# Layer-normalised masked graph attention with residuals and a feed-forward output stage

A Trainium2 kernel in raw Bass, and a series of changes to it. Each change is traced through the code, then its result is given.

The first block walks eight groups of 512 tokens in two alternating buffer halves: the vector and gpsimd engines normalise, the tensor engine transposes and projects queries, the scalar engine copies high parts, and values and queries are stored to DRAM. The second block runs 256 score tiles, eight query blocks of 32 key tiles, with an adjacency bias, a running maximum, exponentials that trail the scores by `LAG - AHEAD` steps and weighted sums that trail them by `LAG`. The third block reloads those results with their coefficients, adds the residual and carries the tokens through the later layers to the output. Within a block the engines are ordered by counting semaphores: an instruction that another one depends on, or the last of a batch of them, increments one, and each DMA has added 16 once it is complete.

## The inputs

The reference program's inputs, by name, type and shape:

~~~text
x: float32 [4096, 256]
adj: bool [4096, 4096]
L0_gnn_masked_x: float32 [4096, 256]
L0_gnn_Wlq: float32 [256, 256]
L0_gnn_Wlk: float32 [256, 256]
L0_gnn_Wlv: float32 [256, 256]
L0_gnn_blv: float32 [256]
L0_gnn_Wgq: float32 [256, 256]
L0_gnn_Wgk: float32 [256, 256]
L0_gnn_Wgv: float32 [256, 256]
L0_gnn_bgv: float32 [256]
L0_gnn_Wes: float32 [256, 1]
L0_gnn_Wev: float32 [256, 256]
L0_gnn_bev: float32 [256]
L0_ffn_ln_g: float32 [256]
L0_ffn_ln_b: float32 [256]
L0_ffn_attn_w: float32 [256, 256]
L0_ffn_attn_b: float32 [256]
L0_ffn_gate_w: float32 [8, 256]
L0_ffn_fc1_w: float32 [8, 1024, 256]
L0_ffn_fc1_b: float32 [8, 1024]
L0_ffn_fc2_w: float32 [8, 256, 1024]
L0_ffn_fc2_b: float32 [8, 256]
L0_ffn_next_w: float32 [256, 256]
L0_ffn_next_b: float32 [256]
~~~

## The kernel

This version passes the check below. Parts that the changes do not touch are left out, as marked.

~~~python
import concourse.bass as bass
from concourse import mybir
from contextlib import ExitStack
fp32 = mybir.dt.float32
fp32r = mybir.dt.float32r
uint8 = mybir.dt.uint8
ALU = mybir.AluOpType
ACT = mybir.ActivationFunctionType
AX = mybir.AxisListType
N, D, E, HID = 4096, 256, 8, 1024
P = 128
KD = D // P
NT = N // P
CH = 512
TG = CH // P
NG = N // CH
HB = HID // P
RUN = 2 * P
SCALE = 1.0 / 16.0
MASKED = -1.0e9 / SCALE
EPS = 1e-5
WLV, WEV, WATT, WNEXT = range(4)
BLOCKS = E
KT = NT
TILES = BLOCKS * KT
LEAD = 5
LAG = KT + LEAD
SLOTS = 38
AHEAD = 2
LASTS = KT - 1
VRING = 3
def wait(engine, semaphore, value):
    if isinstance(value, int) and value <= 0:
        return
    engine.wait_ge(semaphore, value)
# ... lines 36 to 42 left out
def gnn_moe_kernel(nc, x, mx, mxT, adj, wlqT, wlkT, wgkT, wgqT, wgv, bgv, wes, wlv, blv, wev, bev,
                   ln_g, ln_b, attn_wT, attn_b, next_wT, next_b, b1, b2, wffn, out):
    def scratch(name, shape, dt=fp32):
        return nc.dram_tensor(name, shape, dt, kind="Internal").ap()
# ... lines 47 to 55 left out
    with ctx:
        def sb(name, shape, dt=fp32):
            return ctx.enter_context(nc.sbuf_tensor(name, shape, dt))
# ... lines 59 to 72 left out
        def ps(stack, name, shape=(P, CH)):
            return stack.enter_context(nc.psum_tensor(name, list(shape), fp32))
        def sem(name):
            return ctx.enter_context(nc.semaphore(name))
        settled = {}
        def settle(engine):
            if engine.engine not in settled:
                settled[engine.engine] = sem(f"settled_{len(settled)}")
            engine.sem_inc(settled[engine.engine], 1)
        def is_tile(t, which):
            return isinstance(t, int) and t == which
# ... lines 84 to 92 left out
        SLOT = CH * 4
# ... lines 94 to 105 left out
        early_end = rings_at + 7 * SLOT + 2 * 2 * SLOT + 2 * SLOT
        q_at = early_end
        q_raw = rings("q_raw", [P, 2, KD, CH])
        q_lo = nc.alloc_sbuf_tensor_at("q_lo", [P, 2, KD, CH], fp32r, offset=q_at)
        q_hi = rings("q_hi", [P, 2, KD, CH], fp32r)
        v_in = rings("v_in", [P, VRING, 2, 2 * D], fp32r)
        adj8 = rings("adj8", [P, 2, 4 * CH], uint8)
        bias = rings("bias", [P, 2, CH])
        mxt = rings("mxt", [P, D])
        dotted = rings("dotted", [P, 2, D])
        extras = rings("extras", [P, 2, 2, TG])
        extra_top = rings("extra_top", [P, 2, TG])
        top = rings("top", [P, 2, TG])
        extra_gap = rings("extra_gap", [P, 2, TG])
        extra_exp = rings("extra_exp", [P, 2, 2, TG])
        coefs = rings("coefs", [P, 6, TG])
        den, extra_sum, local_top = coefs[:, 3], coefs[:, 4], coefs[:, 5]
        TAIL = SLOTS - 9
        tail = region(slots_at + TAIL * SLOT, rings_at)
        w_all = nc.alloc_sbuf_tensor_at("w_all", [P, 4, KD, D], fp32, offset=slots_at + TAIL * SLOT)
        w_low = tail("w_low", [P, 4, KD, D], fp32r)
        w_high = tail("w_high", [P, 4, KD, D], fp32r)
        gv_b = tail("gv_b", [P, D])
        attc_b = tail("attc_b", [P, D])
        a = region(slots_at, slots_at + TAIL * SLOT)
        xg = a("xg", [P, 2, TG, D])
# ... lines 132 to 164 left out
        row_ps = ps(pa, "row_ps")
        attc_ps = ps(pa, "attc_ps")
        x_in = [sem(f"x_in{i}") for i in range(2)]
        mg_in = [sem(f"mg_in{i}") for i in range(2)]
        wq_loaded, wg_loaded, w_loaded, rows_loaded, wlv_loaded = (
            sem(n) for n in ("wq_loaded", "wg_loaded", "w_loaded", "rows_loaded", "wlv_loaded"))
        ident_ready, consts_ready, ones_ready = sem("ident_ready"), sem("consts_ready"), sem("ones_ready")
        stats_done, mv_ready, veps_ready, rstd_ready, ln_ready = (
            sem(n) for n in ("stats_done", "mv_ready", "veps_ready", "rstd_ready", "ln_ready"))
        vhi_ready, vlo_ready, tr_done, thi_ready, tlo_ready = (
            sem(n) for n in ("vhi_ready", "vlo_ready", "tr_done", "thi_ready", "tlo_ready"))
        mhi_ready, mlo_ready, mlo_0_ready, q_done, q_copied, q_stored = (
            sem(n) for n in ("mhi_ready", "mlo_ready", "mlo_0_ready", "q_done", "q_copied", "q_stored"))
        qw_done, qw_ready, qwhi_ready, qwlo_ready, gw_done, gw_ready = (
            sem(n) for n in ("qw_done", "qw_ready", "qwhi_ready", "qwlo_ready", "gw_done", "gw_ready"))
        xtotal_ready, xbar_ready, xbar_added, xbar_fixed, lnb_ready, rows_done, attc_done, attg_ready = (
            sem(n) for n in ("xtotal_ready", "xbar_ready", "xbar_added", "xbar_fixed", "lnb_ready", "rows_done",
                             "attc_done", "attg_ready"))
        wlv_ready, whi_ready, wlo_ready, w_stored, row_ready, rows_stored = (
            sem(n) for n in ("wlv_ready", "whi_ready", "wlo_ready", "w_stored", "row_ready", "rows_stored"))
        v_stored = [sem(f"v_stored{i}") for i in range(2)]
        q_loaded = [sem(f"q_loaded{i}") for i in range(2)]
        adj_in = [sem(f"adj_in{i}") for i in range(2)]
        v_loaded = [sem(f"v_loaded{i}") for i in range(VRING)]
        mx_loaded, qhi_ready, qlo_ready = sem("mx_loaded"), sem("qhi_ready"), sem("qlo_ready")
        def load_queries(sp, n):
            sp.dma_start(q_raw[:, n % 2], q_dram[n]).then_inc(q_loaded[n % 2], 16)
        def load_adjacency(sp, g):
            sp.dma_start(adj8[:, g % 2], adj[g // (KT // 4), g % (KT // 4)]).then_inc(adj_in[g % 2], 16)
        def load_values(sp, i):
            sp.dma_start(v_in[:, i % VRING].bitcast(fp32),
                         v_dram[2 * i % KT:2 * i % KT + 2].rearrange("t p c -> p t c")).then_inc(v_loaded[i % VRING], 16)
        def load_masked_rows(sp, n, j):
            row = j // 2 * (N // 2) + n * RUN + j % 2 * P
            sp.dma_start(mxt[:, :], mx[row:row + P]).then_inc(mx_loaded, 16)
        def groups(eng, group):
            for g in range(2):
                group(g, g % 2)
            with eng.Fori(1, NG // 2 - 1) as h:
                for pp in range(2):
                    group(2 * h + pp, pp, h=h)
            for g in range(NG - 2, NG):
                group(g, g % 2)
        def is_group(g, *which):
            return isinstance(g, int) and g in which
        with nc.Block() as block:
            @block.sync
            def _(sp):
                def load_x(g, pp):
                    sp.dma_start(xg[:, pp], x[bass.ds(g * CH, CH)].rearrange("(t p) d -> p t d", p=P)).then_inc(x_in[pp], 16)
                def load_masked(g, pp):
                    for m in range(2):
                        sp.dma_start(mg_raw[:, pp, :, m * RUN:(m + 1) * RUN],
                                     mxT[:, bass.ds(m * (N // 2) + g * RUN, RUN)].rearrange("(k p) q -> p k q", p=P)).then_inc(mg_in[pp], 16)
                load_x(0, 0)
                for n, w in enumerate((wlqT, wlkT)):
# ... lines 221 to 230 left out
                def group(g, pp, h=None):
                    if not is_group(g, NG - 2, NG - 1):
                        sp.wait_ge(ln_ready, g + 1)
                        settle(sp)
                        load_x(g + 2, pp)
                    if is_group(g, 0):
                        sp.wait_ge(qw_done, 1)
                        for n, w in enumerate((wgkT, wgqT)):
                            sp.dma_start(wq_in[:, n], kblocks(w)).then_inc(wg_loaded, 16)
                    if not is_group(g, NG - 2, NG - 1):
                        sp.wait_ge(q_done, 2 * g + 2)
                        settle(sp)
                        load_masked(g + 2, pp)
                    if is_group(g, NG - 2):
                        sp.dma_start(wgv_in[:, :, :], kblocks(wgv)).then_inc(wg_loaded, 16)
                        for dst, row in ((gv_b, bgv), (attc_b, attn_b), (wes_b, wes)):
                            sp.dma_start(dst[:, :], row.partition_broadcast(P)).then_inc(rows_loaded, 16)
                        load_adjacency(sp, 0)
                        load_adjacency(sp, 1)
                        sp.wait_ge(q_stored, 32 * (NG - 2))
                        load_queries(sp, 0)
                        load_queries(sp, 1)
                        load_masked_rows(sp, 0, 0)
                    sp.wait_ge(q_copied, 2 * g + 2)
                    settle(sp)
                    for k in range(KD):
                        sp.dma_start(q_dram[bass.ds(g, 1), :, k, :].rearrange("t p q -> p (t q)"), q_out[:, k, :]).then_inc(q_stored, 16)
                groups(sp, group)
            @block.gpsimd
            def _(pool):
                nc.gpsimd.memset(mhalf[:, :], -0.5).then_inc(consts_ready, 1)
                nc.gpsimd.memset(ones[:, :], 1.0).then_inc(consts_ready, 1)
                nc.gpsimd.memset(share[:, :], 1.0 / N).then_inc(consts_ready, 1)
                nc.gpsimd.memset(ident[:, :], 0.0).then_inc(ident_ready, 1)
                pool.wait_ge(ident_ready, 1)
                nc.gpsimd.affine_select(out=ident[:, :], in_=ident[:, :], compare_op=ALU.not_equal, fill=1.0, base=0,
                                        pattern=[[-1, P]], channel_multiplier=1).then_inc(ident_ready, 1)
                pool.wait_ge(consts_ready, 3)
                def reciprocal_deviation(g, pp):
                    pool.wait_ge(mv_ready, 4 * g + 4)
                    settle(pool)
                    nc.gpsimd.tensor_scalar(veps[:, :], mv[:, pp, :, 1], EPS, 0.0, ALU.add, ALU.add).then_inc(veps_ready, 1)
                    pool.wait_ge(veps_ready, g + 1)
                    nc.gpsimd.tensor_tensor(out=rstd[:, pp, :], in0=veps[:, :], in1=mhalf[:, :], op=ALU.pow).then_inc(rstd_ready, 1)
                def low_masked(g, pp):
                    pool.wait_ge(mhi_ready, g + 1)
                    nc.gpsimd.tensor_tensor(out=mg_lo[:, pp, 0], in0=mg_raw[:, pp, 0], in1=mg_hi[:, pp, 0].bitcast(fp32),
                                            op=ALU.subtract).then_inc(mlo_0_ready, 1)
                def group(g, pp, h=None):
                    if not is_group(g, NG - 1):
                        reciprocal_deviation(g + 1, 1 - pp)
                        low_masked(g + 1, 1 - pp)
                    pool.wait_ge(vhi_ready, g + 1)
                    nc.gpsimd.tensor_tensor(out=vst[:, pp, :, D:2 * D], in0=lnf[:, pp],
                                            in1=vst[:, pp, :, 0:D].bitcast(fp32), op=ALU.subtract).then_inc(vlo_ready, 1)
                reciprocal_deviation(0, 0)
                low_masked(0, 0)
                groups(pool, group)
            @block.vector
            def _(dve):
# ... lines 291 to 302 left out
                def group(g, pp, h=None):
                    h = g // 2 if h is None else h
                    dve.wait_ge(rstd_ready, g + 1)
                    for j in range(TG):
                        last = nc.vector.tensor_scalar(lnf[:, pp, j, 1:D], xg[:, pp, j, 1:D], mv[:, pp, j, 0:1], rstd[:, pp, j:j + 1],
                                                       ALU.subtract, ALU.mult)
                    last.then_inc(ln_ready, 1)
                    if not is_group(g, NG - 1):
                        moments(g + 1, 1 - pp, h + pp)
                    if is_group(g, 0):
                        dve.wait_ge(qwhi_ready, 1)
                        nc.vector.tensor_tensor(qw_lo[:, :, :], qw[:, :, :], qw_hi[:, :, :].bitcast(fp32),
                                                ALU.subtract).then_inc(qwlo_ready, 1)
                        low_masked(0, 0)
                    for k in range(KD):
                        dve.wait_ge(thi_ready, 2 * g + k + 1)
                        nc.vector.tensor_tensor(lnT_lo[:, k, bass.ds(g * CH, CH)], tr_ps[k][:, :],
                                                lnT_hi[:, k, bass.ds(g * CH, CH)].bitcast(fp32), ALU.subtract).then_inc(tlo_ready, 1)
                    if not is_group(g, NG - 1):
                        low_masked(g + 1, 1 - pp)
# ... lines 323 to 335 left out
                nc.vector.tensor_copy(w_all[0:1, WLV, 0, :], blv_row[:, :]).then_inc(wlv_ready, 1)
                dve.wait_ge(thi_ready, 2 * NG)
                nc.vector.tensor_reduce(xtotal[:, :], xsum[:, :, :], AX.X, ALU.add).then_inc(xtotal_ready, 1)
                dve.wait_ge(xtotal_ready, 1)
                dve.wait_ge(consts_ready, 3)
                for k in range(KD):
                    nc.vector.tensor_scalar(xbar_c[:, k], share[:, :], xtotal[:, k:k + 1], None, ALU.mult).then_inc(xbar_ready, 1)
                dve.wait_ge(rows_loaded, 16 * 5)
                dve.wait_ge(attc_done, 1)
                nc.vector.tensor_tensor(attc_b[:, :], attc_ps[:, 0:D], attc_b[:, :], ALU.add).then_inc(row_ready, 1)
                dve.wait_ge(xbar_added, 1)
                nc.vector.tensor_scalar(xbar_c[0:1, 0], gw_ps[0:1, 0:P], -1.0, 1.0, ALU.mult, ALU.add).then_inc(xbar_fixed, 1)
                dve.wait_ge(rows_done, 1)
                nc.vector.tensor_tensor(gv_b[:, :], row_ps[:, 0:D], gv_b[:, :], ALU.add).then_inc(row_ready, 1)
                nc.vector.tensor_copy(wg_b[:, :], row_ps[:, D:2 * D]).then_inc(row_ready, 1)
            @block.scalar
            def _(act):
                def high_masked(g, pp, h):
                    act.wait_ge(mg_in[pp], 32 * h + 32)
                    wait(act, q_done, 2 * g - 2)
                    nc.scalar.activation(mg_hi[:, pp], mg_raw[:, pp], ACT.Copy).then_inc(mhi_ready, 1)
                def store_values(g, pp):
                    act.wait_ge(vlo_ready, g + 1)
                    settle(act)
                    act.dma_start(v_dram[bass.ds(g * TG, TG)].rearrange("t p c -> p t c"), vst[:, pp].bitcast(fp32)).then_inc(v_stored[pp], 16)
                def group(g, pp, h=None):
                    h = g // 2 if h is None else h
                    if not is_group(g, 0):
                        store_values(g - 1, 1 - pp)
                    act.wait_ge(ln_ready, g + 1)
                    wait(act, v_stored[pp], 16 * h)
                    nc.scalar.activation(vst[:, pp, :, 0:D], lnf[:, pp], ACT.Copy).then_inc(vhi_ready, 1)
                    if is_group(g, 0):
                        high_masked(0, 0, 0)
                    for k in range(KD):
                        act.wait_ge(tr_done, 2 * g + k + 1)
                        nc.scalar.activation(lnT_hi[:, k, bass.ds(g * CH, CH)], tr_ps[k][:, :], ACT.Copy,
                                             accum_out=xsum[:, k, bass.ds(g, 1)]).then_inc(thi_ready, 1)
                    if not is_group(g, NG - 1):
                        high_masked(g + 1, 1 - pp, h + pp)
                    if is_group(g, 0):
                        act.wait_ge(rows_loaded, 16 * 2)
                        act.wait_ge(consts_ready, 3)
                        for k in range(KD):
                            nc.scalar.activation(lnb_c[:, k], ones[:, :], ACT.Copy, scale=lnb[:, k:k + 1]).then_inc(lnb_ready, 1)
                    if is_group(g, NG - 1):
                        act.wait_ge(q_loaded[0], 16)
                        nc.scalar.activation(q_hi[:, 0], q_raw[:, 0], ACT.Copy).then_inc(qhi_ready, 1)
                    wait(act, q_stored, 32 * g)
                    for k in range(KD):
                        act.wait_ge(q_done, 2 * g + k + 1)
                        nc.scalar.activation(q_out[:, k, :], q_ps[k][:, :], ACT.Copy).then_inc(q_copied, 1)
                    if is_group(g, 1):
                        act.wait_ge(w_loaded, 64)
                        act.wait_ge(attc_done, 1)
                        for k in range(KD):
                            nc.scalar.activation(w_all[:, WATT, k], w_all[:, WATT, k], ACT.Copy,
                                                 scale=lng[:, k:k + 1]).then_inc(attg_ready, 1)
                    if is_group(g, NG - 2):
                        act.wait_ge(gw_done, 1)
                        nc.scalar.activation(wq_in[:, 0], gw_ps[:, :].rearrange("p (k n) -> p k n", k=KD), ACT.Copy).then_inc(gw_ready, 1)
                act.wait_ge(qw_ready, 2)
                nc.scalar.activation(qw_hi[:, :, :], qw[:, :, :], ACT.Copy).then_inc(qwhi_ready, 1)
                groups(act, group)
                store_values(NG - 1, (NG - 1) % 2)
            @block.tensor
            def _(pe):
                def fold(out, done):
                    for m in range(KD):
                        for k in range(KD):
                            last = nc.tensor.matmul(out[:, m * D:(m + 1) * D], wq_in[:, 0, k, m * P:(m + 1) * P], wq_in[:, 1, k, :],
                                                    start=k == 0, stop=k == KD - 1)
                    last.then_inc(done, 1)
                def group(g, pp, h=None):
                    def queries(m):
                        pe.wait_ge(mlo_ready, g + 1)
                        pe.wait_ge(mlo_0_ready, g + 1)
                        if m == 0:
                            wait(pe, q_copied, 2 * g)
                        ms = slice(m * P, (m + 1) * P)
                        split_product(nc, q_ps[m][:, :],
                                      [(qw_hi[:, k, ms], qw_lo[:, k, ms]) for k in range(KD)],
                                      [(mg_hi[:, pp, k], mg_lo[:, pp, k]) for k in range(KD)]).then_inc(q_done, 1)
                    if is_group(g, NG - 1):
                        queries(0)
                    pe.wait_ge(ln_ready, g + 1)
                    wait(pe, tlo_ready, 2 * g)
                    for k in range(KD):
                        for j in range(TG):
                            last = nc.tensor.transpose(tr_ps[k][:, j * P:(j + 1) * P], lnf[:, pp, j, k * P:(k + 1) * P], ident[:, :])
                        last.then_inc(tr_done, 1)
                    if is_group(g, 0):
                        pe.wait_ge(qwlo_ready, 1)
                    if not is_group(g, NG - 1):
                        queries(0)
                    queries(1)
                    if is_group(g, 1):
                        pe.wait_ge(lnb_ready, 2)
                        pe.wait_ge(w_loaded, 64)
                        for k in range(KD):
                            last = nc.tensor.matmul(attc_ps[:, 0:D], lnb_c[:, k], w_all[:, WATT, k], start=k == 0, stop=k == KD - 1)
                        last.then_inc(attc_done, 1)
                    if is_group(g, NG - 2):
                        pe.wait_ge(wg_loaded, 32)
                        fold(gw_ps, gw_done)
                pe.wait_ge(wq_loaded, 32)
                fold(qw_ps, qw_done)
                pe.wait_ge(ident_ready, 2)
                groups(pe, group)
                pe.wait_ge(xbar_ready, 2)
                pe.wait_ge(gw_ready, 1)
                for k in range(KD):
                    last = nc.tensor.matmul(gw_ps[:, 0:P], ones[:, :], xbar_c[:, k], start=k == 0, stop=k == KD - 1)
                last.then_inc(xbar_added, 1)
                pe.wait_ge(wg_loaded, 48)
                pe.wait_ge(xbar_fixed, 1)
                for n, w in enumerate((wgv_in, wq_in[:, 0])):
                    for k in range(KD):
                        last = nc.tensor.matmul(row_ps[:, n * D:(n + 1) * D], xbar_c[:, k], w[:, k, :],
                                                start=k == 0, stop=k == KD - 1)
                last.then_inc(rows_done, 1)
        pa.close()
        pb = ExitStack()
        s_ps = [ps(pb, f"s_ps{i}") for i in range(3)]
        u_ps = [ps(pb, f"u_ps{k}") for k in range(KD)]
# ... lines 461 to 472 left out
        sum_done, gsum_ready, den_ready, rden_ready, coef_ready, coef_stored = (
            sem(n) for n in ("sum_done", "gsum_ready", "den_ready", "rden_ready", "coef_ready", "coef_stored"))
        STEPS = TILES + LAG
        def ends_block(t):
            x = t - LAG
            return x // KT - 1 if x >= KT and x % KT == 0 else None
        with nc.Block() as block:
            @block.sync
            def _(sp):
                for pp in range(2):
                    sp.wait_ge(v_stored[pp], 16 * (NG // 2))
                for i in range(VRING):
                    load_values(sp, i)
                sp.wait_ge(row_ready, 3)
                for r, row in enumerate((gv_b, attc_b)):
                    sp.dma_start(rows_dram[r], row[:, :]).then_inc(rows_stored, 16)
                sp.wait_ge(wlo_ready, 4)
                sp.dma_start(whi_dram, w_high[:, :, :, :].bitcast(fp32)).then_inc(w_stored, 16)
                sp.dma_start(wlo_dram, w_low[:, :, :, :].bitcast(fp32)).then_inc(w_stored, 16)
                for t in range(STEPS + 8):
                    n, k = divmod(t, KT)
                    if t % 4 == 0 and 2 <= t // 4 + 1 < TILES // 4:
                        sp.wait_ge(bias_ready, t)
                        load_adjacency(sp, t // 4 + 1)
                    i = (t - LAG + 4) // 2
                    if (t - LAG) % 2 == 0 and VRING <= i < TILES // 2:
                        sp.wait_ge(pv_done, 2 * i - 4)
                        load_values(sp, i)
                    if k == 1 and 1 <= n < BLOCKS - 1:
                        sp.wait_ge(score_done, KT * n)
                        load_queries(sp, n + 1)
                    if k in (7, 13, 19, 25) and n < BLOCKS:
                        m = 4 * n + (k - 7) // 6 + 1
                        if m < 4 * BLOCKS:
                            sp.wait_ge(extra_dotted, 2 * m)
                            load_masked_rows(sp, m // 4, m % 4)
                    ended = ends_block(t - 3)
                    if ended is not None:
                        sp.wait_ge(ulow_ready, 2 * ended + 2)
                        sp.dma_start(uhi_dram[ended], uT_high[:, :, :].bitcast(fp32)).then_inc(u_stored, 16)
                        sp.dma_start(ulo_dram[ended], uT_low[:, :, :].bitcast(fp32)).then_inc(u_stored, 16)
                    ended = ends_block(t - 6)
                    if ended is not None:
                        sp.wait_ge(coef_ready, 3 * ended + 3)
                        sp.dma_start(coef_dram[ended], coefs[:, 0:3]).then_inc(coef_stored, 16)
                sp.wait_ge(w_stored, 32)
                sp.wait_ge(rows_stored, 32)
                sp.wait_ge(u_stored, 32 * BLOCKS)
                sp.wait_ge(coef_stored, 16 * BLOCKS)
            @block.gpsimd
            def _(pool):
                def bias_of(t):
                    if t % 4 == 0:
                        g = t // 4
                        pool.wait_ge(adj_in[g % 2], 16 * (g // 2) + 16)
                    wait(pool, masked, t - 1)
                    nc.gpsimd.tensor_scalar(bias[:, t % 2], adj8[:, t // 4 % 2, t % 4 * CH:(t % 4 + 1) * CH], -MASKED, MASKED,
                                            ALU.mult, ALU.add).then_inc(bias_ready, 1)
                def low_weight(y):
                    pool.wait_ge(phi_ready, y + 1)
                    pool.wait_ge(pall_ready, y + 1)
                    wait(pool, pv_done, y - 1)
                    nc.gpsimd.tensor_tensor(out=p_lo[:, y % 2], in0=p_all[:, y % 2], in1=p_hi[:, y % 3].bitcast(fp32),
                                            op=ALU.subtract).then_inc(plo_ready, 1)
                def low_queries(n, k):
                    pool.wait_ge(qhi_ready, n + 1)
                    nc.gpsimd.tensor_tensor(out=q_lo[:, n % 2, k], in0=q_raw[:, n % 2, k], in1=q_hi[:, n % 2, k].bitcast(fp32),
                                            op=ALU.subtract).then_inc(qlo_ready, 1)
                def low_result(n, k):
                    pool.wait_ge(uhigh_ready, n + 1)
                    pool.wait_ge(sum_done, n + 1)
                    nc.gpsimd.tensor_tensor(out=uT_low[:, k], in0=uT[:, k], in1=uT_high[:, k].bitcast(fp32),
                                            op=ALU.subtract).then_inc(ulow_ready, 1)
                low_queries(0, 0)
                low_queries(0, 1)
                bias_of(0)
                for n in range(4):
                    pool.wait_ge(whi_ready, n + 1)
                    nc.gpsimd.tensor_tensor(out=w_low[:, n], in0=w_all[:, n], in1=w_high[:, n].bitcast(fp32),
                                            op=ALU.subtract).then_inc(wlo_ready, 1)
                    bias_of(n + 1) if n == 0 else None
                for t in range(STEPS):
                    n, k = divmod(t, KT)
                    if t > 0 and t + 1 < TILES:
                        bias_of(t + 1)
                    y = t - LAG + AHEAD
                    if 0 <= y < TILES:
                        low_weight(y)
                    if k in (10, 11) and n + 1 < BLOCKS:
                        low_queries(n + 1, k - 10)
                    for d in range(KD):
                        ended = ends_block(t - 1 - d)
                        if ended is not None:
                            low_result(ended, d)
                for d in range(KD):
                    low_result(BLOCKS - 1, d)
            @block.vector
            def _(dve):
# ... lines 571 to 576 left out
                def mask(t):
# ... lines 578 to 583 left out
                    wait(dve, pall_ready, t - SLOTS + 1)
                    nc.vector.tensor_tensor(scores[:, t % SLOTS], s_ps[t % 3][:, :], bias[:, t % 2], ALU.add).then_inc(masked, 1)
                def keep(t):
                    n, k = divmod(t, KT)
# ... lines 588 to 590 left out
                    if k == 1:
                        nc.vector.tensor_tensor(kept_ps[:, :], scores[:, (t - 1) % SLOTS], scores[:, t % SLOTS], ALU.max).then_inc(kept, 1)
                        return
                    dve.wait_ge(kept, LASTS * n + k - 1)
                    if k == LASTS:
                        wait(dve, turned, n)
                    nc.vector.tensor_tensor(top_keys[:, :] if k == LASTS else kept_ps[:, :], kept_ps[:, :], scores[:, t % SLOTS],
                                            ALU.max).then_inc(kept, 1)
                def pick_top(n):
                    dve.wait_ge(turned, n + 1)
                    nc.vector.tensor_reduce(local_top, mt_ps[:, :].rearrange("p (t q) -> p t q", t=TG), AX.X, ALU.max).then_inc(local_ready, 1)
                    dve.wait_ge(local_ready, n + 1)
                    dve.wait_ge(extra_topped, n + 1)
                    nc.vector.tensor_tensor(top[:, n % 2], local_top, extra_top[:, n % 2], ALU.max).then_inc(top_ready, 1)
                    dve.wait_ge(top_ready, n + 1)
                    wait(dve, spread_done, n)
                    nc.vector.tensor_copy(top_spread[:, :, :], top[:, n % 2, :].unsqueeze(2).to_broadcast([P, TG, P])).then_inc(spread_ready, 1)
                def extra_scores(n, j):
                    dve.wait_ge(mx_loaded, 16 * (4 * n + j) + 16)
                    nc.vector.tensor_tensor_reduce(out=dotted[:, 0], in0=mxt[:, :], in1=wg_b[:, :], scale=1.0, scalar=0.0,
                                                   op0=ALU.mult, op1=ALU.add, accum_out=extras[:, n % 2, 0, j:j + 1]).then_inc(extra_dotted, 1)
                    nc.vector.tensor_tensor_reduce(out=dotted[:, 1], in0=mxt[:, :], in1=wes_b[:, :], scale=1.0 / SCALE, scalar=0.0,
                                                   op0=ALU.mult, op1=ALU.add, accum_out=extras[:, n % 2, 1, j:j + 1]).then_inc(extra_dotted, 1)
                def top_extra(n):
                    dve.wait_ge(extra_dotted, 8 * n + 8)
                    nc.vector.tensor_tensor(extra_top[:, n % 2], extras[:, n % 2, 0], extras[:, n % 2, 1], ALU.max).then_inc(extra_topped, 1)
                def gap_extra(n):
                    dve.wait_ge(top_ready, n + 1)
                    wait(dve, extra_exped, n)
                    for r in range(2):
                        nc.vector.tensor_tensor(extra_gap[:, r], extras[:, n % 2, r], top[:, n % 2], ALU.subtract).then_inc(gap_ready, 1)
                def take_second(n):
                    dve.wait_ge(pv_done, KT * n + KT)
                    wait(dve, u_stored, 32 * n)
                    nc.vector.tensor_copy(uT[:, 1], u_ps[1][:, :]).then_inc(u1_copied, 1)
                def shares(n):
                    dve.wait_ge(extra_exped, n + 1)
                    nc.vector.tensor_tensor(extra_sum, extra_exp[:, n % 2, 0], extra_exp[:, n % 2, 1], ALU.add).then_inc(gsum_ready, 1)
                    dve.wait_ge(gsum_ready, n + 1)
                    dve.wait_ge(sum_done, n + 1)
                    nc.vector.tensor_tensor(den, mt_ps[:, 0:TG], extra_sum, ALU.add).then_inc(den_ready, 1)
                    dve.wait_ge(den_ready, n + 1)
                    wait(dve, coef_stored, 16 * n)
                    nc.vector.reciprocal(coefs[:, 0], den).then_inc(coef_ready, 1)
                    dve.wait_ge(coef_ready, 3 * n + 1)
                    for r in range(2):
                        nc.vector.tensor_tensor(coefs[:, 1 + r], extra_exp[:, n % 2, r], coefs[:, 0], ALU.mult).then_inc(coef_ready, 1)
                for t in range(STEPS):
                    n, k = divmod(t, KT)
                    ended = ends_block(t)
                    if ended is not None:
                        take_second(ended)
                    if n > 0 and k == 1 and n <= BLOCKS:
# ... lines 644 to 662 left out
            def _(act):
                def exponentials(y):
                    act.wait_ge(centred, y + 1)
                    wait(act, pv_done, y - 2)
                    nc.scalar.activation(p_hi[:, y % 3], scores[:, y % SLOTS], ACT.Exp, scale=SCALE).then_inc(phi_ready, 1)
                    wait(act, plo_ready, y - 1)
                    nc.scalar.activation(p_all[:, y % 2], scores[:, y % SLOTS], ACT.Exp, scale=SCALE).then_inc(pall_ready, 1)
                def high_queries(n):
                    act.wait_ge(q_loaded[n % 2], 16 * (n // 2) + 16)
                    nc.scalar.activation(q_hi[:, n % 2], q_raw[:, n % 2], ACT.Copy).then_inc(qhi_ready, 1)
                def take_first(n):
                    act.wait_ge(pv_done, KT * n + KT)
                    wait(act, u_stored, 32 * n)
                    nc.scalar.activation(uT[:, 0], u_ps[0][:, :], ACT.Copy).then_inc(u0_copied, 1)
                def high_result(n):
                    act.wait_ge(u0_copied, n + 1)
                    act.wait_ge(u1_copied, n + 1)
                    nc.scalar.activation(uT_high[:, :, :], uT[:, :, :], ACT.Copy).then_inc(uhigh_ready, 1)
                def extra_weights(n):
                    act.wait_ge(gap_ready, 2 * n + 2)
                    nc.scalar.activation(extra_exp[:, n % 2], extra_gap[:, :, :], ACT.Exp, scale=SCALE).then_inc(extra_exped, 1)
                act.wait_ge(attg_ready, 2)
                act.wait_ge(wlv_ready, 3)
                for n in range(4):
                    nc.scalar.activation(w_high[:, n], w_all[:, n], ACT.Copy).then_inc(whi_ready, 1)
                for t in range(STEPS):
                    n, k = divmod(t, KT)
                    ended = ends_block(t)
                    if ended is not None:
                        take_first(ended)
                    y = t - LAG + AHEAD
                    if 0 <= y < TILES:
                        exponentials(y)
                    if n > 0 and k == 5 and n <= BLOCKS:
                        extra_weights(n - 1)
                    if k == 9 and n + 1 < BLOCKS:
                        high_queries(n + 1)
                    ended = ends_block(t - 1)
                    if ended is not None:
                        high_result(ended)
                take_first(BLOCKS - 1)
                high_result(BLOCKS - 1)
            @block.tensor
            def _(pe):
# ... lines 707 to 733 left out
                def turn_tops(n):
                    pe.wait_ge(kept, LASTS * n + LASTS)
                    wait(pe, den_ready, n - 1)
                    for j in range(TG):
                        last = nc.tensor.transpose(mt_ps[:, j * P:(j + 1) * P], top_keys[:, j * P:(j + 1) * P], ident[:, :])
# ... lines 739 to 745 left out
                def add_up(n):
                    pe.wait_ge(u0_copied, n + 1)
                    pe.wait_ge(top_ready, min(n + 2, BLOCKS))
                    for j in range(TG):
                        last = nc.tensor.matmul(mt_ps[:, j:j + 1], uT[0:1, 0, j * P:(j + 1) * P], ident[0:1, 0:1], start=True, stop=True)
# ... lines 751 to 766 left out
        HR = 4
# ... lines 768 to 850 left out
        WLEFT = 3
# ... lines 852 to 854 left out
        with nc.Block() as block:
            @block.sync
            def _(sp):
# ... lines 858 to 861 left out
                def load_results(n):
                    sp.dma_start(uT_hi[:, :, :].bitcast(fp32), uhi_dram[n]).then_inc(u_loaded, 16)
                    sp.dma_start(uT_lo[:, :, :].bitcast(fp32), ulo_dram[n]).then_inc(u_loaded, 16)
                    sp.dma_start(coef4[:, :, :], coef_dram[n]).then_inc(u_loaded, 16)
                def load_inputs(n):
                    for m in range(2):
                        row = m * (N // 2) + n * RUN
                        sp.dma_start(mT[:, :, m * RUN:(m + 1) * RUN], mxT[:, bass.ds(row, RUN)].rearrange("(k p) q -> p k q", p=P)).then_inc(mt_loaded, 16)
                    for m in range(2):
                        row = m * (N // 2) + n * RUN
                        tiles = slice(2 * m, 2 * m + 2)
                        sp.dma_start(mx4[:, tiles], mx[bass.ds(row, RUN)].rearrange("(t p) d -> p t d", p=P)).then_inc(x_loaded, 16)
                        sp.dma_start(x4[:, tiles], x[bass.ds(row, RUN)].rearrange("(t p) d -> p t d", p=P)).then_inc(x_loaded, 16)
                def load_tokens(n):
                    wait(sp, x1_ready, 2 * n)
# ... lines 877 to 923 left out
            def _(pool):
                def reciprocal_deviation(n, r):
                    pool.wait_ge(cmv_ready, 8 * n + 2 * r + 2)
                    settle(pool)
                    nc.gpsimd.tensor_scalar(cve[:, r], cmv[:, r, :, 1], EPS, 0.0, ALU.add, ALU.add).then_inc(cve_ready, 1)
                    pool.wait_ge(cve_ready, 4 * n + r + 1)
                    nc.gpsimd.tensor_tensor(out=crstd[:, r], in0=cve[:, r], in1=mhalf2[:, :], op=ALU.pow).then_inc(crstd_ready, 1)
# ... lines 931 to 937 left out
                def extra_values(n):
# ... lines 939 to 941 left out
                    for tt in range(TG):
                        wait(pool, kt_ready, 4 * n + tt)
                        settle(pool)
                        for r, row in enumerate((gvc_b, bev_b)):
                            nc.gpsimd.tensor_scalar(kt_part[:, r], row[:, :], coef4[:, 1 + r, tt:tt + 1], 0.0,
                                                    ALU.mult, ALU.add).then_inc(ktpart_ready, 1)
                        pool.wait_ge(ktpart_ready, 8 * n + 2 * tt + 2)
                        nc.gpsimd.tensor_tensor(out=kt[:, tt], in0=kt_part[:, 0], in1=kt_part[:, 1], op=ALU.add).then_inc(kt_ready, 1)
                def attention_bias(n, q):
                    pool.wait_ge(xf_ready, 4 * n + 2 * q + 2)
                    wait(pool, xa_ready, 2 * n + q - 1)
                    for s in range(2):
                        nc.gpsimd.tensor_tensor(out=xfa[:, 2 * q + s], in0=xf[:, 2 * q + s], in1=atc_b[:, :], op=ALU.add).then_inc(xfa_ready, 1)
                def output(e, m):
                    pool.wait_ge(zg_ready, 2 * e + m + 1)
                    wait(pool, out_stored[m], 16 * e)
                    pool.wait_ge(x1_moved, 16 * e + 16)
                    nc.gpsimd.tensor_tensor(out=o4[:, m], in0=zg[:, m], in1=x1_here[:, 2 * m:2 * m + 2], op=ALU.add).then_inc(o_ready, 1)
                def body(e, here=True, ahead=True, past=True, beyond=True):
                    n = e + 1
# ... lines 962 to 992 left out
            def _(dve):
                def combine(n, tt):
# ... lines 995 to 997 left out
                    nc.vector.scalar_tensor_tensor(out=comb[:, tt % 2], in0=bank[:, D:2 * D], scalar=coef4[:, 2, tt:tt + 1],
                                                   in1=kt[:, tt], op0=ALU.mult, op1=ALU.add).then_inc(comb_ready, 1)
                    dve.wait_ge(comb_ready, 4 * n + tt + 1)
                    nc.vector.scalar_tensor_tensor(out=res[:, tt], in0=bank[:, 0:D], scalar=coef4[:, 0, tt:tt + 1],
                                                   in1=comb[:, tt % 2], op0=ALU.mult, op1=ALU.add).then_inc(vp_taken, 1)
                def residual(n, q):
                    tiles = slice(2 * q, 2 * q + 2)
                    dve.wait_ge(vp_taken, 4 * n + 2 * q + 2)
                    dve.wait_ge(x_loaded, 64 * n + 64)
                    nc.vector.tensor_tensor(resm[:, :, :], res[:, tiles], mx4[:, tiles], ALU.max).then_inc(resm_ready, 1)
                    dve.wait_ge(resm_ready, 2 * n + q + 1)
                    wait(dve, x1_saved, 16 * n)
                    nc.vector.tensor_tensor(x1_next[:, tiles], resm[:, :, :], x4[:, tiles], ALU.add).then_inc(x1_ready, 1)
                def moments(n, r, tiles):
                    for s in range(2):
# ... lines 1013 to 1123 left out
                def high_masked(n):
                    act.wait_ge(mt_loaded, 32 * n + 32)
                    wait(act, proj_done, 4 * n)
                    high(mT_hi[:, :, :], mT[:, :, :], mthi_ready)
# ... lines 1128 to 1292 left out
def kernel(**inputs):
# ... lines 1294 to 1296 left out
    def g(name):
        return np.asarray(inputs[name])
# ... lines 1299 to 1315 left out
    for name, a in arrays.items():
        fed[f"in_{name}"] = np.ascontiguousarray(a)
        args.append(nc.dram_tensor(f"in_{name}", a.shape, mybir.dt.from_np(a.dtype), kind="ExternalInput").ap())
    args.append(nc.dram_tensor("result", (N, D), fp32, kind="ExternalOutput").ap())
# ... lines 1320 to 1323 left out
~~~

## The check

Each version is built for the chip and then run in the instruction-level simulator with its race detector on. The run must end, and the outputs must be finite and agree with the reference within bounds. A version can fail by a data race (a PSUM bank conflict among them), a semaphore race, a deadlock, NaN or inf, wrong values, a read of memory that it has not written, or a refusal by the build. The simulator fills memory that was never written with NaN and refuses most reads of bytes that still belong to an earlier tile.

## Change 1, to the kernel above

~~~diff
--- before.py
+++ after.py
@@ -171,8 +171,8 @@
         ident_ready, consts_ready, ones_ready = sem("ident_ready"), sem("consts_ready"), sem("ones_ready")
         stats_done, mv_ready, veps_ready, rstd_ready, ln_ready = (
             sem(n) for n in ("stats_done", "mv_ready", "veps_ready", "rstd_ready", "ln_ready"))
-        vhi_ready, vlo_ready, tr_done, thi_ready, tlo_ready = (
-            sem(n) for n in ("vhi_ready", "vlo_ready", "tr_done", "thi_ready", "tlo_ready"))
+        vhi_ready, vlo_ready, v_stored, tr_done, thi_ready, tlo_ready = (
+            sem(n) for n in ("vhi_ready", "vlo_ready", "v_stored", "tr_done", "thi_ready", "tlo_ready"))
         mhi_ready, mlo_ready, mlo_0_ready, q_done, q_copied, q_stored = (
             sem(n) for n in ("mhi_ready", "mlo_ready", "mlo_0_ready", "q_done", "q_copied", "q_stored"))
         qw_done, qw_ready, qwhi_ready, qwlo_ready, gw_done, gw_ready = (
@@ -182,7 +182,6 @@
                              "attc_done", "attg_ready"))
         wlv_ready, whi_ready, wlo_ready, w_stored, row_ready, rows_stored = (
             sem(n) for n in ("wlv_ready", "whi_ready", "wlo_ready", "w_stored", "row_ready", "rows_stored"))
-        v_stored = [sem(f"v_stored{i}") for i in range(2)]
         q_loaded = [sem(f"q_loaded{i}") for i in range(2)]
         adj_in = [sem(f"adj_in{i}") for i in range(2)]
         v_loaded = [sem(f"v_loaded{i}") for i in range(VRING)]
@@ -251,6 +250,9 @@
                         load_queries(sp, 0)
                         load_queries(sp, 1)
                         load_masked_rows(sp, 0, 0)
+                    sp.wait_ge(vlo_ready, g + 1)
+                    settle(sp)
+                    sp.dma_start(v_dram[bass.ds(g * TG, TG)].rearrange("t p c -> p t c"), vst[:, pp].bitcast(fp32)).then_inc(v_stored, 16)
                     sp.wait_ge(q_copied, 2 * g + 2)
                     settle(sp)
                     for k in range(KD):
@@ -344,7 +346,7 @@
                 dve.wait_ge(attc_done, 1)
                 nc.vector.tensor_tensor(attc_b[:, :], attc_ps[:, 0:D], attc_b[:, :], ALU.add).then_inc(row_ready, 1)
                 dve.wait_ge(xbar_added, 1)
-                nc.vector.tensor_scalar(xbar_c[0:1, 0], gw_ps[0:1, 0:P], -1.0, 1.0, ALU.mult, ALU.add).then_inc(xbar_fixed, 1)
+                nc.vector.tensor_scalar(xbar_c[0:1, 0], attc_ps[0:1, D:D + P], -1.0, 1.0, ALU.mult, ALU.add).then_inc(xbar_fixed, 1)
                 dve.wait_ge(rows_done, 1)
                 nc.vector.tensor_tensor(gv_b[:, :], row_ps[:, 0:D], gv_b[:, :], ALU.add).then_inc(row_ready, 1)
                 nc.vector.tensor_copy(wg_b[:, :], row_ps[:, D:2 * D]).then_inc(row_ready, 1)
@@ -354,16 +356,10 @@
                     act.wait_ge(mg_in[pp], 32 * h + 32)
                     wait(act, q_done, 2 * g - 2)
                     nc.scalar.activation(mg_hi[:, pp], mg_raw[:, pp], ACT.Copy).then_inc(mhi_ready, 1)
-                def store_values(g, pp):
-                    act.wait_ge(vlo_ready, g + 1)
-                    settle(act)
-                    act.dma_start(v_dram[bass.ds(g * TG, TG)].rearrange("t p c -> p t c"), vst[:, pp].bitcast(fp32)).then_inc(v_stored[pp], 16)
                 def group(g, pp, h=None):
                     h = g // 2 if h is None else h
-                    if not is_group(g, 0):
-                        store_values(g - 1, 1 - pp)
                     act.wait_ge(ln_ready, g + 1)
-                    wait(act, v_stored[pp], 16 * h)
+                    wait(act, v_stored, 16 * (g - 1))
                     nc.scalar.activation(vst[:, pp, :, 0:D], lnf[:, pp], ACT.Copy).then_inc(vhi_ready, 1)
                     if is_group(g, 0):
                         high_masked(0, 0, 0)
@@ -397,7 +393,6 @@
                 act.wait_ge(qw_ready, 2)
                 nc.scalar.activation(qw_hi[:, :, :], qw[:, :, :], ACT.Copy).then_inc(qwhi_ready, 1)
                 groups(act, group)
-                store_values(NG - 1, (NG - 1) % 2)
             @block.tensor
             def _(pe):
                 def fold(out, done):
@@ -443,11 +438,11 @@
                 pe.wait_ge(ident_ready, 2)
                 groups(pe, group)
                 pe.wait_ge(xbar_ready, 2)
-                pe.wait_ge(gw_ready, 1)
                 for k in range(KD):
-                    last = nc.tensor.matmul(gw_ps[:, 0:P], ones[:, :], xbar_c[:, k], start=k == 0, stop=k == KD - 1)
+                    last = nc.tensor.matmul(attc_ps[:, D:D + P], ones[:, :], xbar_c[:, k], start=k == 0, stop=k == KD - 1)
                 last.then_inc(xbar_added, 1)
                 pe.wait_ge(wg_loaded, 48)
+                pe.wait_ge(gw_ready, 1)
                 pe.wait_ge(xbar_fixed, 1)
                 for n, w in enumerate((wgv_in, wq_in[:, 0])):
                     for k in range(KD):
@@ -479,8 +474,7 @@
         with nc.Block() as block:
             @block.sync
             def _(sp):
-                for pp in range(2):
-                    sp.wait_ge(v_stored[pp], 16 * (NG // 2))
+                sp.wait_ge(v_stored, 16 * NG)
                 for i in range(VRING):
                     load_values(sp, i)
                 sp.wait_ge(row_ready, 3)
~~~

The change moves the `vst` stores from the scalar to the sync queue under one semaphore `v_stored`, and moves the `xbar_c` row sum from `gw_ps` to `attc_ps[:, D:D + P]`, with the `gw_ready` wait later. Two things are to be checked: whether `v_stored` at `16 * (g - 1)` proves the same `vst` half stored, and whether the `attc_ps` matmuls are ordered against the vector engine's read of `attc_ps[:, 0:D]`.

Sync adds 16 to `v_stored` per group, so the stores of groups 0 to g-2 make 16(g-1). Before its group g, scalar has passed `wait(act, q_stored, 32 * g)` of group g-1, a count of 32(g-1) that only the q stores through group g-2 can fill. Each was issued on sync behind its group's `vst` store. Both spread 128 partitions over 16 DMA engines, and an engine's increment lands after that engine's earlier writes. The half is stored.

`attc_ps` is `[P, CH]` in fp32, 2048 bytes per partition: one bank holds both `0:D` and `D:D + P`. Vector raises `xbar_ready` to 2, then waits for `rows_loaded` 80 and `attc_done`, then reads `attc_ps[:, 0:D]` and signals `row_ready`. The tensor engine, after `pe.wait_ge(xbar_ready, 2)`, writes the bank at once. That count precedes the read, and no wait of the tensor engine before the write covers `row_ready`.

The Trainium skill's page "PSUM — Partial Sum Buffer" says that two engines in one bank and quadrant collide even at disjoint columns. The write races the read.

Verdict: it fails with a data race.

Result: the version failed with a data race.

~~~text
PsumBankConflict: PSUM bank conflict (core 0): PE WRITE(attc_ps) and the earlier DVE READ(attc_ps) both use PSUM bank 7, partitions 0-31, and nothing orders them: the earlier instruction is DVE instruction #131 and engine PE is only synchronized with DVE instructions through #130. Two engines may not access one 2048-byte PSUM bank within the same 32-partition quadrant at the same time, reads included and whether or not their bytes overlap (here partitions 0-127 on DVE and 0-127 on PE): the bank is one single-ported RAM per partition and the hardware does not arbitrate. On trn2 the NEFF runs to completion and NRT reports TRAINIUM_NC_ERROR_TYPE_PSUM_COLLISION (NRT_EXEC_COMPLETED_WITH_ERR, code 1004), a colliding read can return corrupted data and a colliding Activation or DVE write is mostly dropped; measured for every pairing of a PE write, an Activation read or write and a DVE read or write in one block, clean across quadrants and across banks. Order the two with a semaphore wait, or put them on different banks. (neuron-cc's scheduler fences such pairs, in a pass concourse does not run; Tile serializes the accesses to each PSUM bank.)
[cut]
~~~

## Change 2, to the kernel above

~~~diff
--- before.py
+++ after.py
@@ -171,8 +171,8 @@
         ident_ready, consts_ready, ones_ready = sem("ident_ready"), sem("consts_ready"), sem("ones_ready")
         stats_done, mv_ready, veps_ready, rstd_ready, ln_ready = (
             sem(n) for n in ("stats_done", "mv_ready", "veps_ready", "rstd_ready", "ln_ready"))
-        vhi_ready, vlo_ready, tr_done, thi_ready, tlo_ready = (
-            sem(n) for n in ("vhi_ready", "vlo_ready", "tr_done", "thi_ready", "tlo_ready"))
+        vhi_ready, vlo_ready, v_stored, tr_done, thi_ready, tlo_ready = (
+            sem(n) for n in ("vhi_ready", "vlo_ready", "v_stored", "tr_done", "thi_ready", "tlo_ready"))
         mhi_ready, mlo_ready, mlo_0_ready, q_done, q_copied, q_stored = (
             sem(n) for n in ("mhi_ready", "mlo_ready", "mlo_0_ready", "q_done", "q_copied", "q_stored"))
         qw_done, qw_ready, qwhi_ready, qwlo_ready, gw_done, gw_ready = (
@@ -182,7 +182,6 @@
                              "attc_done", "attg_ready"))
         wlv_ready, whi_ready, wlo_ready, w_stored, row_ready, rows_stored = (
             sem(n) for n in ("wlv_ready", "whi_ready", "wlo_ready", "w_stored", "row_ready", "rows_stored"))
-        v_stored = [sem(f"v_stored{i}") for i in range(2)]
         q_loaded = [sem(f"q_loaded{i}") for i in range(2)]
         adj_in = [sem(f"adj_in{i}") for i in range(2)]
         v_loaded = [sem(f"v_loaded{i}") for i in range(VRING)]
@@ -251,6 +250,9 @@
                         load_queries(sp, 0)
                         load_queries(sp, 1)
                         load_masked_rows(sp, 0, 0)
+                    sp.wait_ge(vlo_ready, g + 1)
+                    settle(sp)
+                    sp.dma_start(v_dram[bass.ds(g * TG, TG)].rearrange("t p c -> p t c"), vst[:, pp].bitcast(fp32)).then_inc(v_stored, 16)
                     sp.wait_ge(q_copied, 2 * g + 2)
                     settle(sp)
                     for k in range(KD):
@@ -354,16 +356,10 @@
                     act.wait_ge(mg_in[pp], 32 * h + 32)
                     wait(act, q_done, 2 * g - 2)
                     nc.scalar.activation(mg_hi[:, pp], mg_raw[:, pp], ACT.Copy).then_inc(mhi_ready, 1)
-                def store_values(g, pp):
-                    act.wait_ge(vlo_ready, g + 1)
-                    settle(act)
-                    act.dma_start(v_dram[bass.ds(g * TG, TG)].rearrange("t p c -> p t c"), vst[:, pp].bitcast(fp32)).then_inc(v_stored[pp], 16)
                 def group(g, pp, h=None):
                     h = g // 2 if h is None else h
-                    if not is_group(g, 0):
-                        store_values(g - 1, 1 - pp)
                     act.wait_ge(ln_ready, g + 1)
-                    wait(act, v_stored[pp], 16 * h)
+                    wait(act, v_stored, 16 * (g - 1))
                     nc.scalar.activation(vst[:, pp, :, 0:D], lnf[:, pp], ACT.Copy).then_inc(vhi_ready, 1)
                     if is_group(g, 0):
                         high_masked(0, 0, 0)
@@ -397,7 +393,6 @@
                 act.wait_ge(qw_ready, 2)
                 nc.scalar.activation(qw_hi[:, :, :], qw[:, :, :], ACT.Copy).then_inc(qwhi_ready, 1)
                 groups(act, group)
-                store_values(NG - 1, (NG - 1) % 2)
             @block.tensor
             def _(pe):
                 def fold(out, done):
@@ -479,8 +474,7 @@
         with nc.Block() as block:
             @block.sync
             def _(sp):
-                for pp in range(2):
-                    sp.wait_ge(v_stored[pp], 16 * (NG // 2))
+                sp.wait_ge(v_stored, 16 * NG)
                 for i in range(VRING):
                     load_values(sp, i)
                 sp.wait_ge(row_ready, 3)
@@ -625,13 +619,13 @@
                     nc.vector.tensor_copy(uT[:, 1], u_ps[1][:, :]).then_inc(u1_copied, 1)
                 def shares(n):
                     dve.wait_ge(extra_exped, n + 1)
-                    nc.vector.tensor_tensor(extra_sum, extra_exp[:, n % 2, 0], extra_exp[:, n % 2, 1], ALU.add).then_inc(gsum_ready, 1)
+                    nc.vector.tensor_tensor(extra_sum[:, :], extra_exp[:, n % 2, 0], extra_exp[:, n % 2, 1], ALU.add).then_inc(gsum_ready, 1)
                     dve.wait_ge(gsum_ready, n + 1)
                     dve.wait_ge(sum_done, n + 1)
-                    nc.vector.tensor_tensor(den, mt_ps[:, 0:TG], extra_sum, ALU.add).then_inc(den_ready, 1)
+                    nc.vector.tensor_tensor(den[:, :], mt_ps[:, 0:TG], extra_sum[:, :], ALU.add).then_inc(den_ready, 1)
                     dve.wait_ge(den_ready, n + 1)
                     wait(dve, coef_stored, 16 * n)
-                    nc.vector.reciprocal(coefs[:, 0], den).then_inc(coef_ready, 1)
+                    nc.vector.reciprocal(coefs[:, 0], den[:, :]).then_inc(coef_ready, 1)
                     dve.wait_ge(coef_ready, 3 * n + 1)
                     for r in range(2):
                         nc.vector.tensor_tensor(coefs[:, 1 + r], extra_exp[:, n % 2, r], coefs[:, 0], ALU.mult).then_inc(coef_ready, 1)
~~~

The change moves the `vst` stores from the scalar to the sync queue, counts them on one semaphore `v_stored`, and writes `[:, :]` after `extra_sum` and `den` in `shares`. Two things are to be checked: whether `v_stored` at `16 * (g - 1)` proves that the earlier store of `vst[:, pp]` has landed, and whether sync's new `vlo_ready` wait can always be met without work queued behind it.

Scalar's group g rewrites `vst[:, pp, :, 0:D]`, last stored in group g-2, and waits for `v_stored` at 16(g-1). Store g-1 may be in flight by then. In group g-1, however, scalar passed `wait(act, q_stored, 32 * g)`, a count of 32(g-1); the q stores of group g-1 need `q_copied` increments that scalar adds only afterwards. So every q store through g-2 had completed, each issued on sync after its group's `vst` store. Both cover 128 partitions, hence 16 DMA engines, and the Trainium skill's page "DMA: Bandwidth & Descriptors" says an increment lands after every earlier write from its engine. Stores 0 to g-2 alone supply the count. The closing `16 * NG`, 128, needs all eight.

Sync's wait for `vlo_ready` at g+1 needs gpsimd's group g, hence `vhi_ready` g+1 and, except in the last group, `mv_ready` 4g+8 and `mhi_ready` g+2. Those need stores through g-2, q stores through g-2, and loads for group g+1, all issued ahead. Behind the wait stand group g's q stores, first demanded in scalar's group g+1, and the loads for group g+3 on. No circle forms. `[:, :]` on the two views selects the same words.

Verdict: it passes the check.

Result: the version passed the check.

## Change 3, on top of change 2

~~~diff
--- before.py
+++ after.py
@@ -112,14 +112,16 @@
         adj8 = rings("adj8", [P, 2, 4 * CH], uint8)
         bias = rings("bias", [P, 2, CH])
         mxt = rings("mxt", [P, D])
-        dotted = rings("dotted", [P, 2, D])
+        dotted = rings("dotted", [P, D])
         extras = rings("extras", [P, 2, 2, TG])
         extra_top = rings("extra_top", [P, 2, TG])
+        local_top = rings("local_top", [P, TG])
         top = rings("top", [P, 2, TG])
         extra_gap = rings("extra_gap", [P, 2, TG])
         extra_exp = rings("extra_exp", [P, 2, 2, TG])
-        coefs = rings("coefs", [P, 6, TG])
-        den, extra_sum, local_top = coefs[:, 3], coefs[:, 4], coefs[:, 5]
+        extra_sum = rings("extra_sum", [P, TG])
+        den = rings("den", [P, TG])
+        coefs = rings("coefs", [P, 3, TG])
         TAIL = SLOTS - 9
         tail = region(slots_at + TAIL * SLOT, rings_at)
         w_all = nc.alloc_sbuf_tensor_at("w_all", [P, 4, KD, D], fp32, offset=slots_at + TAIL * SLOT)
@@ -508,7 +510,7 @@
                     ended = ends_block(t - 6)
                     if ended is not None:
                         sp.wait_ge(coef_ready, 3 * ended + 3)
-                        sp.dma_start(coef_dram[ended], coefs[:, 0:3]).then_inc(coef_stored, 16)
+                        sp.dma_start(coef_dram[ended], coefs[:, :, :]).then_inc(coef_stored, 16)
                 sp.wait_ge(w_stored, 32)
                 sp.wait_ge(rows_stored, 32)
                 sp.wait_ge(u_stored, 32 * BLOCKS)
@@ -592,18 +594,18 @@
                                             ALU.max).then_inc(kept, 1)
                 def pick_top(n):
                     dve.wait_ge(turned, n + 1)
-                    nc.vector.tensor_reduce(local_top, mt_ps[:, :].rearrange("p (t q) -> p t q", t=TG), AX.X, ALU.max).then_inc(local_ready, 1)
+                    nc.vector.tensor_reduce(local_top[:, :], mt_ps[:, :].rearrange("p (t q) -> p t q", t=TG), AX.X, ALU.max).then_inc(local_ready, 1)
                     dve.wait_ge(local_ready, n + 1)
                     dve.wait_ge(extra_topped, n + 1)
-                    nc.vector.tensor_tensor(top[:, n % 2], local_top, extra_top[:, n % 2], ALU.max).then_inc(top_ready, 1)
+                    nc.vector.tensor_tensor(top[:, n % 2], local_top[:, :], extra_top[:, n % 2], ALU.max).then_inc(top_ready, 1)
                     dve.wait_ge(top_ready, n + 1)
                     wait(dve, spread_done, n)
                     nc.vector.tensor_copy(top_spread[:, :, :], top[:, n % 2, :].unsqueeze(2).to_broadcast([P, TG, P])).then_inc(spread_ready, 1)
                 def extra_scores(n, j):
                     dve.wait_ge(mx_loaded, 16 * (4 * n + j) + 16)
-                    nc.vector.tensor_tensor_reduce(out=dotted[:, 0], in0=mxt[:, :], in1=wg_b[:, :], scale=1.0, scalar=0.0,
+                    nc.vector.tensor_tensor_reduce(out=dotted[:, :], in0=mxt[:, :], in1=wg_b[:, :], scale=1.0, scalar=0.0,
                                                    op0=ALU.mult, op1=ALU.add, accum_out=extras[:, n % 2, 0, j:j + 1]).then_inc(extra_dotted, 1)
-                    nc.vector.tensor_tensor_reduce(out=dotted[:, 1], in0=mxt[:, :], in1=wes_b[:, :], scale=1.0 / SCALE, scalar=0.0,
+                    nc.vector.tensor_tensor_reduce(out=dotted[:, :], in0=mxt[:, :], in1=wes_b[:, :], scale=1.0 / SCALE, scalar=0.0,
                                                    op0=ALU.mult, op1=ALU.add, accum_out=extras[:, n % 2, 1, j:j + 1]).then_inc(extra_dotted, 1)
                 def top_extra(n):
                     dve.wait_ge(extra_dotted, 8 * n + 8)
~~~

The change makes `dotted` one `[P, D]` buffer that both reductions of `extra_scores` write, and gives `local_top`, `extra_sum` and `den` their own tensors beside a three-row `coefs`. Two things are to be checked: whether the two writes of `dotted` are ordered with no wait between them, and whether the tensors laid out by `rings` stay disjoint and inside their region.

`extra_scores` opens with `dve.wait_ge(mx_loaded, 16 * (4 * n + j) + 16)` and issues two `tensor_tensor_reduce` instructions. Both now write `dotted[:, :]`, the same 256 words per partition, where the version it starts from gave them rows 0 and 1. In call m the first raises `extra_dotted` from 2m to 2m+1, but vector does not wait for that count before issuing the second. Issue order is not completion; `pick_top` itself puts `dve.wait_ge(local_ready, n + 1)` between two vector instructions that share a buffer. Successive calls are ordered, since sync waits for `extra_dotted` at `2 * m` before the next `load_masked_rows`. The pair inside a call is not, from the first call on.

`rings` is asked for less: `dotted` and `coefs` with the three new tensors hold 1120 bytes per partition against 2144, under separate names.

The sums go to distinct words of `extras`, which `top_extra` reads, while `dotted` takes the products, and no printed line reads it. The race detector's rule is broken all the same: two writes of `dotted` are unordered.

Verdict: it fails with a data race.

Result: the version failed with a data race.

~~~text
RaceCondition: Single-core race (core 0)
WRITE(dotted_65) without proper synchronization with prior op WRITE(dotted_65) which is DVE instruction #148, but this WRITE is only synchronized with DVE instructions through #146.
Prior Instruction I-3263 : DVE TENSOR_TENSOR_REDUCE wait:S[mx_loaded]>=16 out=[dt.float32@dotted_65_set:[[256, 128], [1, 256]], dt.float32@extras_66_set:[[16, 128], [1, 1]]] in=[dt.float32@mxt_64_set:[[256, 128], [1, 256]], dt.float32@wg_b_set:[[256, 128], [1, 256]], 0, 1] isa_opcode=174 verify=True op_name=TENSOR_TENSOR_REDUCE rd1_en=True subdim=0 shape=CustomDveShape.TTSS imm2=0.0 row=1 perf_max=0 stateful=False 
[cut]
~~~
